# A change to a kernel

A Trainium2 kernel in raw Bass. Each change is traced through the code before it is run; then its result is given, and at the end why.

## The inputs

From the reference program:

~~~python
kernel_name = 'mk_hybrid_d1_jaxref_r8_5a811f'
~~~

The reference program's inputs, by name, type and shape:

~~~text
L0_attn_a_u: float32 [16, 256, 128]
L0_attn_a_w_in: float32 [128, 384]
L0_attn_a_b_in: float32 [384]
L0_attn_a_sf_w: float32 [384, 3]
L0_attn_a_sf_b: float32 [384]
L0_attn_a_f_w1: float32 [3, 64]
L0_attn_a_f_b1: float32 [64]
L0_attn_a_freq1: float32 [64]
L0_attn_a_f_w2: float32 [64, 64]
L0_attn_a_f_b2: float32 [64]
L0_attn_a_freq2: float32 [64]
L0_attn_a_f_w3: float32 [64, 64]
L0_attn_a_f_b3: float32 [64]
L0_attn_a_freq3: float32 [64]
L0_attn_a_f_wout: float32 [64, 128]
L0_attn_a_filt_bias: float32 [128]
L0_attn_a_w_out: float32 [128, 128]
L0_attn_a_b_out: float32 [128]
L0_attn_b_w_attn: float32 [128, 384]
L0_attn_b_w_proj: float32 [128, 128]
L0_ffn_gate_w: float32 [128, 8]
L0_ffn_sh_gate: float32 [128, 256]
L0_ffn_sh_up: float32 [128, 256]
L0_ffn_sh_down: float32 [256, 128]
L0_ffn_rt_gate: float32 [8, 128, 256]
L0_ffn_rt_up: float32 [8, 128, 256]
L0_ffn_rt_down: float32 [8, 256, 128]
~~~

## The kernel

This version passes the check below. Parts that the changes do not touch are left out, as marked.

~~~python
from contextlib import ExitStack
import numpy as np
import concourse.bass as bass
from concourse import mybir
F32 = mybir.dt.float32
BF16 = mybir.dt.bfloat16
I32 = mybir.dt.int32
U32 = mybir.dt.uint32
ALU = mybir.AluOpType
ACT = mybir.ActivationFunctionType
AX = mybir.AxisListType
P = 128
B, L, D = 16, 256, 128
TILES = B * L // P
PAIR = 4
PAIRS = TILES // PAIR
PT = PAIR * P
NF = 512
TAU = NF // P
SB = L // P
FB = NF // 2 // P
HALF = NF // 2
ORDER = 64
E = 8
I = 256
IB = I // P
WE = 2 * I + IB * D
CONSTS = 8
RT = TILES + E - 1
RING = 6
BACK_PARTS = ((1, 7), (1,) * 8)
UP_BANKS = 4
WEIGHT_BUFS = 3
REGION = TILES * P
SORTED = -(-((E - 1) * REGION + RT * P) // (8 * P)) * 8 * P
BLANK_ROWS = 8
# ... lines 37 to 43 stand in the diff
IN_GROUP = HEADS // GROUPS
HC = 32
V_AT = HC - HD
V_N = HEADS * HC + V_AT
LN_EPS = 1e-5
ATT_EPS = 1e-6
NO_TOKEN = TILES * P
ROUND = 1.5 * 2.0 ** 23
TWO_PI_BELOW = 2 * 3.1415925
def packed(columns):
    at, where = 0, {}
    for name, n in columns:
        where[name] = (at, at + n)
        at += n
    return where, at
TABLES, TABLES_N = packed([
    ("identity", P), ("decay", TAU * D), ("dft", TAU * NF), ("inverse_dft", 2 * FB * L),
    ("causal", P), ("own_head", P), ("head_of", HEADS), ("head_in_group", IN_GROUP), ("tie_rank", E),
    ("region_share", E), ("region_start", E), ("tile_numbers", RT), ("tile_starts", RT), ("row_number", 1),
    ("dump_numbers", RT), ("token_numbers", TILES)])
WEIGHTS, WEIGHTS_N = packed([
    ("w_in", 3 * D), ("taps", 9), ("b_in", 3), ("sf_b", 3), ("w_out", D), ("gate_w", E),
    ("sh_gate", I), ("sh_up", I), ("sh_down", IB * D), ("w_attn", 3 * D), ("w_proj", D)])
FILTER, FILTER_N = packed([("f_w2", ORDER), ("f_w3", ORDER), ("f_wout", D), ("f_vectors", 6)])
def shape_constants():
    c = {}
    t = np.linspace(0.0, 1.0, NF)
    w = 2 * np.pi * np.arange(NF) / NF
# ... lines 72 to 102 left out
def hybrid_block(nc, x, weights, filter_weights, f_w1, filt_bias, b_out, rt_gate, rt_up, rt_down,
                 tables, positions, out):
    with ExitStack() as ctx:
# ... lines 106 to 109 left out
        bank = [ctx.enter_context(nc.psum_tensor(f"bank{i}", [P, 512], F32)) for i in range(8)]
# ... lines 111 to 207 left out
        def keep_stats(dve, m, first, n, added, count):
            at = m * TILES + first
            dve.wait_ge(added, count)
            wait(dve, e_aggr, at)
            for j in range(n):
                dve.bn_stats(stats_kept[:, j, :], residual[:, first + j, :]).then_inc(e_bn, 1)
            dve.wait_ge(e_bn, at + n)
            for j in range(n):
                dve.bn_aggr(mean_var[:, first + j, :], stats_kept[:, j, :]).then_inc(e_aggr, 1)
        def kept_rstd(pool, m, first, n):
            at = m * TILES + first
            here = rstd[:, first:first + n]
            pool.wait_ge(e_aggr, at + n)
            pool.tensor_tensor(here, mean_var[:, first:first + n, 1], eps_tile[:, 0:n], ALU.add).then_inc(e_eps, n)
# ... lines 222 to 282 left out
        best = sb("best", [P, PAIR])
        half_top = sb("half_top", [P, 2, PAIR])
        score = sb("score", [P, TILES])
        place_f = sb("place_f", [P, PAIR])
        place = sb("place", [P, TILES], I32)
        zeros = sb("zeros", [P, BLANK_N])[:]
        n_tok = sb("n_tok", [P, E])
        n_tiles = sb("n_tiles", [P, E])
        tile_ends = sb("tile_ends", [P, E])
        base_step = sb("base_step", [P, E])
        left_step = sb("left_step", [P, E])
        blank_at = sb("blank_at", [P, 1])
        cmp_e = sb("cmp_e", [P, RT, E - 1])
        cmp_step = sb("cmp_step", [P, RT, E - 1])
        tile_f = sb("tile_f", [P, RT])
        left = sb("left", [P, RT])
        dump = sb("dump", [P, RT])
        tile_expert = sb("tile_expert", [P, RT], I32)
        tile_base = sb("tile_base", [P, RT], I32)
        silu_sh = sb("silu_sh", [P, IB, PT])
        act_sh = prod[:].rearrange("p (r i) t -> p r i t", r=2)
        normed_of = (normed, *(conv_xv[:, c, :].rearrange("p (j d) -> p j d", j=PAIR) for c in range(2)))
        turn_banks = (bank[1], bank[1])
        logits_bank = (bank[2], bank[0])
        rank_bank = (bank[3], bank[4])
        silu_banks = ((bank[4], bank[6]), (bank[5], bank[7]))
        up_banks = ((bank[5], bank[0]), (bank[6], bank[2]))
        down_banks = (bank[7], bank[3])
# ... lines 311 to 327 stand in the diff
        row_in_t = sb("row_in_t", [P, RING, P])
        row_silu = sb("row_silu", [P, RING, I])
        row_act = sb("row_act", [P, RING, I])
        row_weights = sb("row_weights", [P, WEIGHT_BUFS, 2 * I])
        row_out = sb("row_out", [P, RING, D])
        def normed_at(m, k):
            if m == 1 and k < 2:
                return row_silu[:].rearrange("p r i -> p (r i)")[:, k * PT:(k + 1) * PT]
            return wide[:, k * PT:(k + 1) * PT]
        early_shift = sb("early_shift", [P, EARLY * PAIR])
        e_shift = sem("e_shift")
        e_bn, e_aggr, e_eps, e_rstd = sem("e_bn"), sem("e_aggr"), sem("e_eps"), sem("e_rstd")
        e_normed, e_turned, e_copied = sem("e_normed"), sem("e_turned"), sem("e_copied")
        e_logits = sem("e_logits")
        e_seeded = sem("e_seeded")
        e_route = sem("e_route")
        e_placed = sem("e_placed")
        e_ranked = sem("e_ranked")
        e_score = sem("e_score")
        e_rows = sem("e_rows")
        e_sent = sem("e_sent")
        e_tiles = sem("e_tiles")
        e_up, e_silu, e_act, e_down, e_added = (sem(f"e_{n}") for n in ("up", "silu", "act", "down", "added"))
        row_loaded = [sem(f"row_loaded{r}") for r in range(RING)]
        row_turned, row_copied, row_up = sem("row_turned"), sem("row_copied"), sem("row_up")
        row_silued, row_acted, row_down = sem("row_silued"), sem("row_acted"), sem("row_down")
        row_weighted, row_tokened, row_copied_out = sem("row_weighted"), sem("row_tokened"), sem("row_copied_out")
        row_stored = [sem(f"row_stored{r}") for r in range(RING)]
# ... lines 356 to 362 left out
        def routed_to(step, m, k):
            return len(ROUTE) * (PAIRS * m + k) + ROUTE.index(step) + 1
        def placed_to(step, m, k):
            return len(PLACED) * (PAIRS * m + k) + PLACED.index(step) + 1
# ... lines 367 to 374 left out
        def pipelined(parts, n_items, ring=1, before=None, first=None):
            leads = [lead for lead, _ in parts]
            for n in range(-max(leads) if first is None else first, n_items - min(min(leads), 0)):
# ... lines 378 to 382 left out
        def beside(when, ring=1):
            def part(i, r):
                if i * ring + r in when:
                    when[i * ring + r]()
            return part
# ... lines 388 to 419 left out
        a_qz = sem("a_qz")
# ... lines 421 to 453 left out
        def results(m, first, n):
            if m == 0:
                return rows[:, first:first + n, 0:D]
            return scores_odd[:].rearrange("p (t d) -> p t d", t=TILES)[:, first:first + n, :]
# ... lines 458 to 460 left out
        def routed_io(sp, m):
# ... lines 462 to 471 left out
            for k in range(PAIRS):
# ... lines 473 to 475 left out
        def _(sp):
# ... lines 477 to 492 left out
            for k in range(PAIRS):
                sp.wait_ge(e_summed, B + k + 1)
                sp.dma_start(out_v[:, k * PAIR:(k + 1) * PAIR, :], residual[:, k * PAIR:(k + 1) * PAIR, :]
                             ).then_inc(stored, 16)
            sp.wait_ge(stored, 16 * PAIRS)
# ... lines 498 to 524 left out
        def _(pool):
# ... lines 526 to 552 left out
                if k == 0:
                    pool.wait_ge(weights_loaded, 32)
                pool.wait_ge(ln_c.normed, PAIR * (k + 1))
                here = residual[:, bass.ds(k * PAIR, PAIR), :]
                pool.tensor_tensor(here, here, b_out_all[:].rearrange("p (a d) -> p a d", a=1).to_broadcast(
                    [P, PAIR, D]), ALU.add).then_inc(c_bias, 1)
            pair_rstd, send_rows, result_rows = experts_pool(pool, 0)
            def early_shifts(k):
                if k < EARLY:
                    kept_shift(pool, k)
            def first_send():
                send_rows(0)
            def second_send():
                send_rows(1)
            pipelined([(3, each(norm_rstd_c)), (2, each(out_bias)), (2, each(value)),
                       (1, each(spectrum_sums)), (-1, each(pair_rstd)), (-1, each(early_shifts)),
                       (0, beside({6: first_send, 7: second_send}))], PAIRS)
            for k in range(2, PAIRS):
                send_rows(k)
            result_rows()
            def att_rstd(i, r):
                norm_rstd(pool, ln_a, 2 * i + r)
            def att_qz(i, r):
                b = 2 * i + r
                pool.wait_ge(a_k_sum, b + 1)
                wait(pool, a_values, b - 1)
                pool.tensor_tensor(qz[:, r, :], qk(b)[:, 0:L], k_sum, ALU.mult).then_inc(a_qz, 1)
            def att_by_head(i, r):
# ... lines 581 to 586 stand in the diff
            def clear_future(t):
                def part(i, r):
                    b = 2 * i + r
                    for g in COPIED[t]:
                        n = place_in(COPIED, t, g)
                        pool.wait_ge(a_copied, N_COPIED * b + n + 1)
                        wait(pool, a_cleared, N_COPIED * (b - 1) + n + 1)
                        s = scores[r][:, t, g * IN_GROUP:(g + 1) * IN_GROUP, :]
                        pool.affine_select(out=s, in_=s, compare_op=ALU.is_ge, fill=0.0, base=0,
                                           pattern=[[0, IN_GROUP], [1, P]], channel_multiplier=-1).then_inc(a_cleared, 1)
                return part
            pair_rstd, send_rows, result_rows = experts_pool(pool, 1)
            def rstds(*pairs):
                def part():
                    for k in pairs:
                        pair_rstd(k)
                return part
            def first_send():
                pair_rstd(6)
                send_rows(0)
            def second_send():
                send_rows(1)
            pipelined([(2, att_qz), (3, att_by_head), (2, clear_future(0)), (5, att_rstd), (2, clear_future(1)),
                       (0, beside({10: rstds(0), 11: rstds(1), 12: rstds(2, 3), 13: rstds(4, 5), 14: first_send,
                                   15: second_send}, 2))], B, 2)
            pair_rstd(PAIRS - 1)
            for k in range(2, PAIRS):
                send_rows(k)
# ... lines 615 to 617 left out
        def experts_pe(pe, m):
            def turn(k):
                K = PAIRS * m + k
                pe.wait_ge(e_normed, PAIR * (K + 1))
                wait(pe, e_copied, K)
                if k == 0 and m == 0:
                    pe.wait_ge(c_conv, 3 * PAIRS)
                if k == 0 and m == 1:
                    pe.wait_ge(a_relu, B)
# ... lines 627 to 629 left out
            def gate(k):
                K = PAIRS * m + k
# ... lines 632 to 634 left out
                if m == 1 and k < 3:
                    pe.wait_ge(a_v, B)
                    pe.wait_ge(a_recip_copied, B - 2 + k)
# ... lines 638 to 641 left out
            def rank(k):
                K = PAIRS * m + k
# ... lines 644 to 652 left out
                if k == PAIRS - 1:
# ... lines 654 to 657 left out
            def up_half(k, b):
                K = PAIRS * m + k
                pe.wait_ge(e_copied, K + 1)
                wait(pe, e_act, IB * (K - 1) + b + 1)
                if k == 0 and m == 0:
                    pe.wait_ge(*((c_prod, 4 * PAIRS) if b == 0 else (c_gated, PAIRS)))
                if k == 0 and m == 1 and b == 1:
                    pe.wait_ge(a_y, B)
# ... lines 666 to 668 left out
            def down(k):
                K = PAIRS * m + k
                wait(pe, e_added, K)
                if k == 0 and m == 0:
                    pe.wait_ge(c_added, PAIRS)
                if k == 0 and m == 1:
                    pe.wait_ge(a_added, B)
                for b in range(IB):
                    pe.wait_ge(e_act, IB * K + b + 1)
                    for j in range(PAIR):
                        last = mm(pe, down_bank(m, k)[:, j * P:(j + 1) * P], act_sh[:, K % 2, b, j * P:(j + 1) * P],
                                  shared_down[:, b, :], start=(b == 0 and j == 0), stop=(b == IB - 1),
                                  skip_group_check=True)
                last.then_inc(e_down, 1)
            def up(k):
                up_half(k, 0)
                up_half(k, 1)
            def pairs():
                gate(3)
                turn(4)
                down(0)
                rank(3)
                gate(4)
                up_half(1, 0)
                turn(5)
                up_half(1, 1)
                rank(4)
                gate(5)
                down(1)
                turn(6)
                up_half(2, 0)
                rank(5)
                gate(6)
                up_half(2, 1)
                turn(7)
                down(2)
                rank(6)
                gate(7)
                up(3)
                rank(7)
                down(3)
                for k in range(4, LATER):
                    up(k)
                    down(k)
            def row_turn(n):
# ... lines 714 to 716 left out
                pe.transpose(row_turn_banks[m][n % 2][:, 0:P], row_in[:, r, 0:D], ident).then_inc(row_turned, 1)
            def row_up_(n):
                r, N = slot(m, n), RT * m + n
                pe.wait_ge(row_copied, N + 1)
                pe.wait_ge(row_weighted, N + 1)
                wait(pe, row_acted, N - UP_BANKS + 1)
                if n == UP_BANKS - 1:
                    pe.wait_ge(e_added, PAIRS * m + LATER)
                for b in range(2 * IB):
                    last = mm(pe, row_up_banks[m][n % UP_BANKS][:, b * P:(b + 1) * P],
                              row_weights[:, N % WEIGHT_BUFS, b * P:(b + 1) * P], row_in_t[:, r, :])
                last.then_inc(row_up, 1)
            def row_down_(n):
                r, N = slot(m, n), RT * m + n
                expert = pe.value_load(tile_expert[0:1, n:n + 1], min_val=0, max_val=E - 1)
                pe.wait_ge(row_acted, N + 1)
                wait(pe, row_copied_out, N - 1)
                for b in range(IB):
                    last = mm(pe, row_down_banks[m][n % 2][:, 0:D], row_act[:, r, b * P:(b + 1) * P],
                              experts[:, bass.ds(expert * WE + 2 * I + b * D, D)],
                              start=(b == 0), stop=(b == IB - 1))
                last.then_inc(row_down, 1)
            def row_tiles():
                pe.wait_ge(e_tiles, tabled_to("tile_expert", m))
                pipelined([(3, each(row_turn)), (2, each(row_up_)), (0, each(row_down_))], RT)
                pe.wait_ge(row_acted, RT * (m + 1))
                up(LATER)
                down(LATER)
# ... lines 745 to 751 stand in the diff
                return slice(h * ORDER, (h + 1) * ORDER)
            def filter_first():
                pe.wait_ge(filter_loaded, 48)
                for h in range(2):
                    last = mm(pe, bank[4][half(h), 0:HALF], f_w1_sb[:], positions_sb[:, h * HALF:(h + 1) * HALF])
                last.then_inc(flt_pe, 1)
            def filter_layer(n, w):
                pe.wait_ge(flt_act, n)
                for h in range(2):
                    last = mm(pe, bank[4][half(h), 0:HALF], w[half(h), :], filter_h[half(h), :])
                last.then_inc(flt_pe, 1)
            def filter_out():
                pe.wait_ge(flt_act, 3)
                for h in range(2):
                    for t in range(TAU // 2):
                        last = mm(pe, bank[7 - 2 * h][:, t * D:(t + 1) * D], filter_h[half(h), t * P:(t + 1) * P],
                                  f_wout_sb[half(h), :])
                    last.then_inc(flt_pe, 1)
            def spectrum_blocks():
                return [(c, f, (c * FB + f) * D) for c in range(2) for f in range(FB)]
            def spectrum_of_bias():
                pe.wait_ge(dft_loaded, 16)
                pe.wait_ge(decay_loaded, 32)
                for c, f, at in spectrum_blocks():
                    mm(pe, bank[6][:, at:at + D], dft[0:1, 0, c, f * P:(f + 1) * P], filt_bias_row[:],
                       start=(at == 0), stop=False, skip_group_check=True)
            def spectrum_of(t):
# ... lines 779 to 791 left out
            def turn_value(k):
                pe.wait_ge(c_value, k + 1)
                pe.wait_ge(ln_c.copied, min(k + 2, PAIRS))
# ... lines 795 to 808 left out
            def inverse(k):
                pe.wait_ge(c_spect, 2 * k + 2)
                wait(pe, c_gated, k)
                if k == 0:
                    pe.wait_ge(inverse_loaded, 16)
                    pe.wait_ge(flt, FLT_SPECTRUM)
                    pe.wait_ge(flt_act, FLT_COPIED)
                y = spect_y[:].rearrange("p c (f b d) -> p c f b d", f=FB, b=2)
                for b in range(2):
                    for c in range(2):
                        for f in range(FB):
                            last = mm(pe, bank[6][:, b * L:(b + 1) * L], y[:, c, f, b, :], inverse_dft[:, c, f, :],
                                      start=(c == 0 and f == 0), stop=(c == 1 and f == FB - 1))
                last.then_inc(c_inverse, 1)
            def project_out(k):
                pe.wait_ge(c_gated, k + 1)
                wait(pe, c_added, k)
                if k == 0:
                    pe.wait_ge(weights_loaded, 32)
                for j in range(PAIR):
                    last = mm(pe, bank[7][:, j * P:(j + 1) * P], gated[:, j * P:(j + 1) * P], w_out_sb)
                last.then_inc(c_out, 1)
            def conv_turn(k):
                wait(pe, c_value_copied, k - 1)
                if k == 0:
                    pe.wait_ge(ident_loaded, 16)
                norm_turn(pe, ln_c, k, bank[0])
# ... lines 836 to 842 stand in the diff
                gate(0)
            def second_gate():
                gate(2)
            def second_turn():
                turn(1)
                rank(0)
            def first_shared():
                rank(1)
                up_half(0, 0)
                turn(3)
            def third_gate():
                gate(1)
            def third_turn():
                turn(2)
            filter_first()
            filter_layer(1, f_w2_sb)
            filter_layer(2, f_w3_sb)
            conv_turn(0)
            filter_out()
            project(0)
            spectrum_of_bias()
            for t in range(TAU):
                spectrum_of(t)
                if t == 1:
                    conv_turn(1)
            pipelined([(0, beside({6: first_turn})), (1, each(turn_value)), (2, each(project)),
                       (0, beside({6: first_gate, 7: second_gate})), (0, each(inverse)),
                       (0, beside({6: second_turn, 7: first_shared})), (1, each(forward)), (0, beside({6: third_gate})),
                       (3, each(conv_turn)), (0, each(project_out)), (0, beside({6: third_turn}))], PAIRS, 1,
                      {6: tables_there}, first=-1)
            rank(2)
            up_half(0, 1)
            pe.wait_ge(loaded_experts, 16 * len(expert_loads))
            pairs()
            row_tiles()
# ... lines 878 to 880 left out
            def att_project(i, r):
                b = 2 * i + r
                pe.wait_ge(ln_a.copied, b + 1)
                wait(pe, a_relu, b)
                mm(pe, bank[1][:, 0:L], w_attn_sb[:, 0:D], normed_t[:, 0:L])
                mm(pe, bank[1][:, L:2 * L], w_attn_sb[:, D:2 * D], normed_t[:, 0:L]).then_inc(a_proj, 1)
                for t in range(AT):
                    last = mm(pe, bank[0][:, t * D:(t + 1) * D], normed_t[:, t * P:(t + 1) * P],
                              w_attn_sb[:, 2 * D:3 * D])
                last.then_inc(a_vproj, 1)
            def att_scores(t):
                def part(i, r):
                    b = 2 * i + r
                    pe.wait_ge(a_by_head, IN_GROUP * (b + 1))
                    for g in range(GROUPS):
                        was_b, was_t = (b, 0) if t else (b - 1, 1)
                        if g in MASKED_BY_VECTOR[was_t]:
                            wait(pe, a_masked, N_MASKED * was_b + place_in(MASKED_BY_VECTOR, was_t, g) + 1)
                        else:
                            wait(pe, a_copied, N_COPIED * was_b + place_in(COPIED, was_t, g) + 1)
                        rows_g = slice(HC * g, HC * (g + 1))
                        mm(pe, bank[4 + g][:].rearrange("p (j q) -> p j q", j=IN_GROUP),
                           qk(b)[rows_g, L + t * P:L + (t + 1) * P], q_by_head[rows_g, r, :, t * P:(t + 1) * P]
                           ).then_inc(a_score, 1)
                return part
            def att_turn_keys(i, r):
                b = 2 * i + r
# ... lines 908 to 914 stand in the diff
                pe.wait_ge(a_k_tok, b + 1)
                pe.wait_ge(a_v, b + 1)
                mm(pe, bank[3][:, 2 * P:3 * P].rearrange("p (h e) -> p h e", e=HD), k_tok[:],
                   v_wide[:, b % 3, 0, 0:HEADS * HC].rearrange("p (h c) -> p h c", c=HC)[:, :, V_AT:HC]
                   ).then_inc(a_state_mm, 1)
            def att_den(i, r):
                b = 2 * i + r
                pe.wait_ge(a_qz, b + 1)
                wait(pe, a_y, b)
                for t in range(AT):
                    last = mm(pe, bank[2][:, 2 * P + t * HEADS:2 * P + (t + 1) * HEADS], qz[:, r, t * P:(t + 1) * P],
                              head_of)
# ... lines 927 to 932 stand in the diff
                mm(pe, bank[2][:, P:2 * P], state[:, r, :], qk(b)[:, P:2 * P], stop=False, skip_group_check=True)
                for t in (1, 0):
                    for j in range(IN_GROUP):
                        for g in range(GROUPS):
                            h = g * IN_GROUP + j
                            at = h * HC + V_AT - j * HD
                            last = mm(pe, bank[2][HC * g:HC * (g + 1), t * P:(t + 1) * P],
                                      v_wide[:, b % 3, t, at:at + HC], scores[r][:, t, h, :],
                                      start=False, stop=(j == IN_GROUP - 1), skip_group_check=True)
                last.then_inc(a_values, 1)
            def att_recip(i, r):
                b = 2 * i + r
                pe.wait_ge(a_wide, b + 1)
                pe.wait_ge(a_v, min(b + 3, B))
                if b >= B - 2:
                    pe.wait_ge(e_route, routed_to("is_top", 1, b - (B - 2)))
                for t in range(AT):
                    last = pe.transpose(bank[0][:, (2 + t) * P:(3 + t) * P], den_wide[:, t * P:(t + 1) * P], ident)
                last.then_inc(a_recip, 1)
            def att_out(i, r):
                b = 2 * i + r
                pe.wait_ge(a_y, b + 1)
                pe.wait_ge(a_state, min(b + 2, B))
# ... lines 956 to 962 stand in the diff
                return lambda: gate(k)
            def opening():
                rank(0)
                up_half(0, 0)
                gate(2)
                turn(3)
                rank(1)
            def closing():
                up_half(0, 1)
                rank(2)
# ... lines 973 to 981 stand in the diff
            def keep(k):
                K = PAIRS * m + k
                act.wait_ge(e_turned, K + 1)
                copy(act, normed_at(m, k), turn_banks[m][:]).then_inc(e_copied, 1)
            def scale_rows(k):
                K = PAIRS * m + k
                act.wait_ge(e_route, routed_to("top", m, k))
                act.activation(half_top[:, K % 2, :], top[:, K % 2, :], ACT.Tanh, scale=0.5).then_inc(e_score, 1)
                act.wait_ge(e_score, 2 * K + 1)
                act.activation(score[:, k * PAIR:(k + 1) * PAIR], half_top[:, K % 2, :], ACT.Identity,
                               bias=held[:, 13:14], scale=0.5).then_inc(e_score, 1)
                act.wait_ge(e_score, 2 * K + 2)
                for j in range(PAIR):
                    t = k * PAIR + j
                    act.activation(rows[:, t, 0:D], normed_of[k % NORMED_BUFS][:, j, :], ACT.Identity,
                                   bias=held[:, 15:16], scale=score[:, t:t + 1]).then_inc(e_rows, 1)
            def silu_half(k, b):
                K = PAIRS * m + k
                act.wait_ge(e_up, IB * K + b + 1)
                wait(act, e_act, IB * (K - 1) + b + 1)
                act.activation(silu_sh[:, b, :], silu_bank(m, k, b)[:], ACT.Silu).then_inc(e_silu, 1)
            def shared_silu(k):
                silu_half(k, 0)
                silu_half(k, 1)
            def silu_table():
                act.wait_ge(const_made, CONSTS)
                act.activation(held[:, 14:15], held[:, 15:16], ACT.Silu)
            def pairs():
# ... lines 1010 to 1025 left out
                for k in range(4, LATER):
                    shared_silu(k)
            def row_copy(n):
# ... lines 1029 to 1031 left out
                copy(act, row_in_t[:, r, :], row_turn_banks[m][n % 2][:, 0:P]).then_inc(row_copied, 1)
            def row_silu_(n):
# ... lines 1034 to 1036 left out
                act.activation(row_silu[:, r, :], row_up_banks[m][n % UP_BANKS][:, 0:I], ACT.Silu).then_inc(row_silued, 1)
# ... lines 1038 to 1042 left out
            def row_tiles():
                pipelined([(3, each(row_copy)), (2, each(row_silu_)), (0, each(row_result))], RT)
                for k in range(LATER, PAIRS):
                    shared_silu(k)
            return silu_table, keep, scale_rows, silu_half, pairs, row_tiles
        @block.scalar
        def _(act):
# ... lines 1050 to 1096 left out
            silu_table, keep, scale_rows, silu_half, pairs, row_tiles = experts_act(act, 0)
            def early_apply(k):
                act.wait_ge(e_shift, 2 * k + 2)
                if k == 0:
                    act.wait_ge(ln_c.turned, PAIRS)
                else:
                    act.wait_ge(c_value, PAIRS)
# ... lines 1104 to 1130 left out
            pipelined([(0, beside({6: second_apply})), (1, each(copy_value)), (1, beside({0: copy_spectrum})),
                       (2, each(tap2)), (3, each(conv_apply)), (3, each(copy_normed)),
                       (0, beside({5: first_apply, 6: third_apply, 7: first_silu}))], PAIRS, 1, first=-1)
            silu_half(0, 1)
            pairs()
            row_tiles()
# ... lines 1137 to 1182 left out
            def att_recip_copy(i, r):
                b = 2 * i + r
                act.wait_ge(a_recip, b + 1)
                act.wait_ge(ln_a.turned, min(b + 4, B))
                wait(act, a_y, b)
                copy(act, recip, bank[0][:, L:2 * L]).then_inc(a_recip_copied, 1)
            silu_table, keep, scale_rows, silu_half, pairs, row_tiles = experts_act(act, 1)
# ... lines 1190 to 1200 left out
            pipelined([(1, att_wide), (4, att_apply), (2, att_scores_copy(0)), (1, att_recip_copy),
                       (0, beside({12: keeps(0), 13: keeps(1), 14: opening, 15: closing}, 2)), (4, att_normed),
                       (2, att_scores_copy(1)), (2, att_k), (4, att_features), (4, att_v),
                       (0, beside({13: first_scale}, 2))], B, 2, {13: silu_table})
            pairs()
            row_tiles()
        def experts_dve(dve, m):
# ... lines 1208 to 1212 left out
            def apply_kept(k):
                K = PAIRS * m + k
# ... lines 1215 to 1230 left out
            def choose(k):
                K = PAIRS * m + k
# ... lines 1233 to 1249 left out
            def find_place(k):
                K = PAIRS * m + k
                dve.wait_ge(e_ranked, K + 1)
                rank = rank_bank[m][:, 0:PE_TILES].rearrange("p (t e) -> p t e", e=E)
                placed_step("place_of", k, dve.tensor_tensor(r_a[:], rank, chosen[:, K % 2, 1:PAIR + 1, :], ALU.mult))
# ... lines 1255 to 1294 left out
            def gate_up(k, b):
                K = PAIRS * m + k
                dve.wait_ge(e_silu, IB * K + b + 1)
                wait(dve, e_down, K - 1)
                dve.tensor_tensor(act_sh[:, K % 2, b, :], silu_sh[:, b, :], up_bank(m, k, b)[:], ALU.mult
                                  ).then_inc(e_act, 1)
            def add_shared(k):
                dve.wait_ge(e_down, PAIRS * m + k + 1)
                here = residual[:, k * PAIR:(k + 1) * PAIR, :]
                dve.tensor_tensor(here, here, down_bank(m, k)[:].rearrange("p (j d) -> p j d", j=PAIR), ALU.add
                                  ).then_inc(e_added, 1)
            def pairs():
                choose(3)
                gate_up(0, 1)
                apply_kept(5)
                find_place(3)
                choose(4)
                apply_kept(6)
                add_shared(0)
                gate_up(1, 0)
                gate_up(1, 1)
                find_place(4)
                choose(5)
                apply_kept(7)
                add_shared(1)
                gate_up(2, 0)
                find_place(5)
                choose(6)
                gate_up(2, 1)
                find_place(6)
                choose(7)
                add_shared(2)
                gate_up(3, 0)
                find_place(7)
                gate_up(3, 1)
                tile_experts()
                tile_bases()
                gate_up(4, 0)
# ... lines 1333 to 1345 stand in the diff
                wait(dve, row_down, N - RING + 1)
                dve.tensor_tensor(row_act[:, r, :], row_silu[:, r, :], row_up_banks[m][n % UP_BANKS][:, I:2 * I], ALU.mult
                                  ).then_inc(row_acted, 1)
            def row_expert(n):
                N = RT * m + n
                e = dve.value_load(tile_expert[0:1, n:n + 1], min_val=0, max_val=E - 1)
                wait(dve, row_up, N - WEIGHT_BUFS + 1)
                dve.tensor_scalar(row_weights[:, N % WEIGHT_BUFS, :], experts[:, bass.ds(e * WE, 2 * I)], 1.0, None,
                                  ALU.mult).then_inc(row_weighted, 1)
            def row_numbers(n):
                r = slot(m, n)
                dve.wait_ge(row_loaded[r], 16 * (uses(m, n) + 1))
                wait(dve, row_stored[r], 16 * uses(m, n))
                dve.tensor_tensor(row_token[:, r:r + 1], row_in[:, r, D:D + 1], dump[:, n:n + 1], ALU.max
                                  ).then_inc(row_tokened, 1)
            def row_tiles():
                pipelined([(3, lambda i, r: row_expert(i) if i >= WEIGHT_BUFS else None), (2, each(row_gate_up)),
                           (2, each(row_numbers))], RT)
                gate_up(LATER, 0)
                gate_up(LATER, 1)
                add_shared(LATER)
                gate_up(LATER + 1, 0)
            return apply_kept, choose, find_place, gate_up, add_shared, pairs, row_tiles
        def add_routed(dve, m, first, n):
            part = part_of(m, first // PAIR)
            dve.wait_ge(e_back[m][part], 16 * BACK_PARTS[m][part])
            here = residual[:, first:first + n, :]
            dve.wait_ge(e_added, PAIRS * m + first // PAIR + 1)
            dve.tensor_tensor(here, here, results(m, first, n), ALU.add).then_inc(e_summed, 1)
        @block.vector
        def _(dve):
# ... lines 1377 to 1448 left out
            def gate(k):
# ... lines 1450 to 1467 left out
            apply_kept, choose, find_place, gate_up, add_shared, pairs, row_tiles = experts_dve(dve, 0)
# ... lines 1469 to 1477 left out
            def second_place():
                find_place(1)
                gate_up(0, 0)
# ... lines 1481 to 1489 left out
            pipelined([(3, each(conv_stats_in)), (2, each(short_conv)), (0, beside({6: first_choice, 7: third_choice})),
                       (0, each(gate)), (0, beside({6: first_place, 7: second_place})),
                       (1, beside({0: first_frequency})), (1, each(products)), (0, beside({6: second_choice})),
                       (0, each(add_conv)), (0, each(conv_stats))], PAIRS, 1, {6: tables_there}, first=-1)
            apply_kept(4)
            find_place(2)
            pairs()
            row_tiles()
            def att_in(i, r):
                b = 2 * i + r
                add_routed(dve, 0, b * AT, AT)
# ... lines 1501 to 1526 left out
                return part
            def att_state(i, r):
                b = 2 * i + r
                dve.wait_ge(a_state_mm, b + 1)
                wait(dve, a_values, b - 1)
                dve.tensor_tensor(state[:, r, :], bank[3][:, 2 * P:3 * P], own_head, ALU.mult).then_inc(a_state, 1)
            def att_den(i, r):
                b = 2 * i + r
                dve.wait_ge(a_den_mm, b + 1)
                wait(dve, a_y, b)
                dve.tensor_scalar(den[:], bank[2][:, 2 * P:2 * P + AT * HEADS], ATT_EPS, None, ALU.add
                                  ).then_inc(a_den, 1)
                dve.wait_ge(a_den, 2 * b + 1)
                dve.reciprocal(den[:], den[:]).then_inc(a_den, 1)
            def att_divide(i, r):
                b = 2 * i + r
                dve.wait_ge(a_values, b + 1)
                dve.wait_ge(a_recip_copied, b + 1)
                wait(dve, a_out, b - 1)
                dve.tensor_tensor(att_yt[:, r, :], bank[2][:, 0:L], recip, ALU.mult).then_inc(a_y, 1)
            def att_add(i, r):
                b = 2 * i + r
                dve.wait_ge(a_out, b + 1)
                here = residual[:, bass.ds(b * AT, AT), :]
                dve.tensor_tensor(here, here, bank[3][:, 0:AT * D].rearrange("p (t d) -> p t d", t=AT), ALU.add
                                  ).then_inc(a_added, 1)
            def att_stats(i, r):
                keep_stats(dve, 1, (2 * i + r) * AT, AT, a_added, 2 * i + r + 1)
# ... lines 1555 to 1562 stand in the diff
                apply_kept(0)
            def first_choice():
                apply_kept(1)
                choose(0)
            def second_choice():
                choose(1)
                apply_kept(2)
            def third_apply():
                apply_kept(3)
            def third_choice():
                find_place(0)
                gate_up(0, 0)
                choose(2)
                find_place(1)
            def third_place():
                find_place(2)
                apply_kept(4)
            pipelined([(1, att_den), (1, att_state), (4, att_shift), (3, att_feature_sum), (2, att_mask(0)), (0, att_add),
# ... lines 1581 to 1594 stand in the diff
FLT_LAYER = 3
FLT_LAYERS = 3 * FLT_LAYER + 1
FLT_SPECTRUM = FLT_LAYERS + 2 + 2
FLT_COPIED = 6
def kernel(L0_attn_a_u, L0_attn_a_w_in, L0_attn_a_b_in, L0_attn_a_sf_w, L0_attn_a_sf_b, L0_attn_a_f_w1,
           L0_attn_a_f_b1, L0_attn_a_freq1, L0_attn_a_f_w2, L0_attn_a_f_b2, L0_attn_a_freq2, L0_attn_a_f_w3,
           L0_attn_a_f_b3, L0_attn_a_freq3, L0_attn_a_f_wout, L0_attn_a_filt_bias, L0_attn_a_w_out,
           L0_attn_a_b_out, L0_attn_b_w_attn, L0_attn_b_w_proj, L0_ffn_gate_w, L0_ffn_sh_gate, L0_ffn_sh_up,
           L0_ffn_sh_down, L0_ffn_rt_gate, L0_ffn_rt_up, L0_ffn_rt_down):
    import concourse.bacc as bacc
    from concourse.bass_utils import run_bass_kernel_spmd
    def thirds(a):
        return np.asarray(a).reshape(3, P, -1).transpose(1, 0, 2).reshape(P, -1)
    by_name = {
        "w_in": L0_attn_a_w_in, "taps": thirds(L0_attn_a_sf_w), "b_in": thirds(L0_attn_a_b_in),
        "sf_b": thirds(L0_attn_a_sf_b), "w_out": L0_attn_a_w_out, "gate_w": L0_ffn_gate_w,
        "sh_gate": L0_ffn_sh_gate, "sh_up": L0_ffn_sh_up,
        "sh_down": np.asarray(L0_ffn_sh_down).reshape(IB, P, D).transpose(1, 0, 2).reshape(P, IB * D),
        "w_attn": L0_attn_b_w_attn, "w_proj": L0_attn_b_w_proj}
    vectors = np.stack([np.asarray(v) for v in (L0_attn_a_f_b1, L0_attn_a_freq1, L0_attn_a_f_b2,
                                                L0_attn_a_freq2, L0_attn_a_f_b3, L0_attn_a_freq3)], 1)
    tables, positions = shape_constants()
    arrays = {
        "x": L0_attn_a_u,
        "weights": np.concatenate([np.asarray(by_name[name]) for name in WEIGHTS], 1),
        "filter_weights": np.tile(np.concatenate([np.asarray(L0_attn_a_f_w2), np.asarray(L0_attn_a_f_w3),
                                                  np.asarray(L0_attn_a_f_wout), vectors], 1), (2, 1)),
        "f_w1": L0_attn_a_f_w1, "filt_bias": L0_attn_a_filt_bias, "b_out": L0_attn_a_b_out,
# ... lines 1623 to 1628 left out
    out = nc.dram_tensor("out", (B, L, D), F32, kind="ExternalOutput").ap()
    hybrid_block(nc, *args, out)
    return run_bass_kernel_spmd(nc, [arrays], core_ids=[0]).results[0]["out"]
~~~

## The check

Each version is built for the chip and then run in the instruction-level simulator with its race detector on. The run must end, and the outputs must be finite and agree with the reference within bounds. A version can fail by a data race, a semaphore race, a deadlock, NaN or inf, wrong values, a read of memory that it has not written, or a refusal by the build. The simulator fills memory that was never written with NaN and refuses most reads of bytes that still belong to an earlier tile.

## Change 1, to the kernel above

~~~diff
--- before.py
+++ after.py
@@ -37,7 +37,7 @@
 BLANK_N = BLANK_ROWS * (D + 1)
 PE_TILES = PAIR * E
 NORMED_BUFS = 3
-LATER = PAIRS - 2
+LATER = PAIRS - 3
 EARLY = 3
 HEADS, HD = 16, 8
 GROUPS = 4
@@ -311,17 +311,17 @@
         row_turn_banks = ((bank[1], bank[2]), (bank[0], bank[1]))
         row_up_banks = ((bank[3], bank[4], bank[0], bank[7]), (bank[4], bank[5], bank[2], bank[3]))
         row_down_banks = ((bank[5], bank[6]), (bank[6], bank[7]))
-        def later(first, second, k, b):
-            return (first if k == LATER else second)[b]
+        def later(of_pair, k, b):
+            return of_pair[k - LATER][b]
         def silu_bank(m, k, b):
             r, d = row_up_banks[m], row_down_banks[m]
-            return later((r[3], r[0]), (r[2], d[0]), k, b) if k >= LATER else silu_banks[m][b]
+            return later(((r[3], r[0]), (r[2], d[0]), (r[1], d[0])), k, b) if k >= LATER else silu_banks[m][b]
         def up_bank(m, k, b):
             t, r, d = row_turn_banks[m], row_up_banks[m], row_down_banks[m]
-            return later((t[0], r[1]), (d[1], r[3]), k, b) if k >= LATER else up_banks[m][b]
+            return later(((t[0], r[1]), (d[1], r[3]), (d[1], r[3])), k, b) if k >= LATER else up_banks[m][b]
         def down_bank(m, k):
             if k >= LATER:
-                return row_turn_banks[m][1] if k == LATER else row_up_banks[m][0]
+                return row_up_banks[m][0] if k == LATER + 1 else row_turn_banks[m][1]
             return down_banks[m]
         row_in = sb("row_in", [P, RING, D + 1])
         row_token = sb("row_token", [P, RING], I32)
@@ -581,6 +581,8 @@
                 b = 2 * i + r
                 pool.wait_ge(a_qk, b + 1)
                 wait(pool, a_score, AT * GROUPS * (b - 1))
+                if b == 1:
+                    pool.wait_ge(e_down, PAIRS)
                 for j in range(IN_GROUP):
                     pool.tensor_scalar(q_by_head[:, r, j, :], qk(b)[:, 0:L], head_in_group[:, j:j + 1], 1.0,
                                        ALU.mult, ALU.mult).then_inc(a_by_head, 1)
@@ -745,7 +747,11 @@
                 pe.wait_ge(row_copied_out, RT * (m + 1))
                 up(LATER + 1)
                 down(LATER + 1)
-            return turn, gate, rank, up_half, pairs, row_tiles
+            def last_up():
+                up(LATER + 2)
+            def last_down():
+                down(LATER + 2)
+            return turn, gate, rank, up_half, pairs, row_tiles, last_up, last_down
         @block.tensor
         def _(pe):
             def half(h):
@@ -836,7 +842,7 @@
             def tables_there():
                 pe.wait_ge(const_made, CONSTS)
                 pe.wait_ge(tables_loaded, 16)
-            turn, gate, rank, up_half, pairs, row_tiles = experts_pe(pe, 0)
+            turn, gate, rank, up_half, pairs, row_tiles, last_up, last_down = experts_pe(pe, 0)
             def first_turn():
                 turn(0)
             def first_gate():
@@ -908,7 +914,7 @@
                 wait(pe, a_added, b - 1)
                 wait(pe, a_state, b)
                 if b == 0:
-                    pe.wait_ge(e_added, PAIRS)
+                    pe.wait_ge(e_added, PAIRS - 1)
                 pe.transpose(bank[3][:, 3 * P:4 * P], qk(b)[:, L:L + P], ident).then_inc(a_k_turned, 1)
             def att_state(i, r):
                 b = 2 * i + r
@@ -927,6 +933,8 @@
                 last.then_inc(a_den_mm, 1)
             def att_values(i, r):
                 b = 2 * i + r
+                if b == 0:
+                    pe.wait_ge(e_added, PAIRS)
                 pe.wait_ge(a_masked, N_MASKED * (b + 1))
                 pe.wait_ge(a_cleared, N_COPIED * (b + 1))
                 pe.wait_ge(a_state, b + 1)
@@ -956,7 +964,8 @@
                 for t in range(AT):
                     last = mm(pe, bank[3][:, t * D:(t + 1) * D], att_yt[:, r, t * P:(t + 1) * P], w_proj_sb)
                 last.then_inc(a_out, 1)
-            turn, gate, rank, up_half, pairs, row_tiles = experts_pe(pe, 1)
+            beside_batches = {-4: last_up, -2: last_down}
+            turn, gate, rank, up_half, pairs, row_tiles, last_up, last_down = experts_pe(pe, 1)
             def turns(k):
                 return lambda: turn(k)
             def gates_at(k):
@@ -973,9 +982,11 @@
             pipelined([(2, att_scores(0)), (0, att_out), (1, att_recip), (4, att_turn), (1, att_values), (2, att_scores(1)),
                        (2, att_turn_keys), (0, beside({12: gates_at(0), 13: gates_at(1), 14: opening, 15: closing}, 2)),
                        (4, att_project), (2, att_state), (2, att_den),
-                       (0, beside({11: turns(0), 12: turns(1), 13: turns(2)}, 2))], B, 2)
+                       (0, beside({11: turns(0), 12: turns(1), 13: turns(2)}, 2))], B, 2, beside_batches)
             pairs()
             row_tiles()
+            last_up()
+            last_down()
         def copy(act, out_, in_):
             return act.activation(out_, in_, ACT.Copy)
         def experts_act(act, m):
@@ -1333,13 +1344,10 @@
                 add_shared(3)
                 gate_up(4, 1)
                 row_expert(0)
-                gate_up(5, 0)
                 add_shared(4)
-                gate_up(5, 1)
                 row_expert(1)
                 row_expert(2)
                 blank_table()
-                add_shared(5)
             def row_gate_up(n):
                 r, N = slot(m, n), RT * m + n
                 dve.wait_ge(row_silued, N + 1)
@@ -1555,8 +1563,12 @@
             last_gate_up, last_add = gate_up, add_shared
             def later_gate_up():
                 last_gate_up(LATER + 1, 1)
+                last_gate_up(LATER + 2, 0)
             def later_add():
                 last_add(LATER + 1)
+                last_gate_up(LATER + 2, 1)
+            def last_pair_add():
+                last_add(LATER + 2)
             apply_kept, choose, find_place, gate_up, add_shared, pairs, row_tiles = experts_dve(dve, 1)
             def first_apply():
                 dve.wait_ge(ln_a.turned, B)
@@ -1581,14 +1593,19 @@
                        (5, att_in), (0, att_stats), (3, att_k_sum), (0, beside({14: third_apply}, 2)), (1, att_divide),
                        (2, att_mask(1)), (0, beside({11: first_apply, 12: first_choice, 13: second_choice,
                                                      14: third_choice, 15: third_place}, 2))],
-                      B, 2, {-4: later_gate_up, -3: later_add})
+                      B, 2, {-4: later_gate_up, -3: later_add, -1: last_pair_add})
             pairs()
             row_tiles()
             add_routed(dve, 1, 0, PAIR)
             gate_up(LATER + 1, 1)
             add_routed(dve, 1, PAIR, PAIR)
             add_shared(LATER + 1)
-            for k in range(2, PAIRS):
+            gate_up(LATER + 2, 0)
+            add_routed(dve, 1, 2 * PAIR, PAIR)
+            gate_up(LATER + 2, 1)
+            add_routed(dve, 1, 3 * PAIR, PAIR)
+            add_shared(LATER + 2)
+            for k in range(4, PAIRS):
                 add_routed(dve, 1, k * PAIR, PAIR)
 THIRDS = (1, 2, 0)
 EDGE_STEPS = 7
~~~

### Trace

1. The hunks in order.
 - `LATER` goes from 6 to 5, so pairs 5, 6 and 7 are the late ones.
 - The bank functions take three entries. For m=0, silu banks are k5 (7,3), k6 (0,5), k7 (4,5). Up banks are k5 (1,4), k6 (6,7), k7 (6,7). Down banks are k5 2, k6 3, k7 2.
 - The Pool's `att_by_head` gains `e_down >= 8` at b=1.
 - PE gains `last_up` and `last_down`, both returned. For m=0 they are placed by `{-4: last_up, -2: last_down}`, and for m=1 they follow `row_tiles`.
 - `att_turn_keys` now waits for `e_added >= 7` at b=0, and `att_values` for 8.
 - DVE `pairs` drops pair 5. Pair 7's gates and add go to n=-4, -3 and -1, and for m=1 into the tail.

2. Names and counts. Every unpack of `experts_pe` takes eight values. `beside_batches` captures the m=0 functions before the rebinding, so pair 7 of m=0 runs at PE n=-4 and n=-2. The body of `pipelined` is left out; its printed range starts at `-max(leads)`, which is -4 on PE and -5 on DVE. Both dictionaries fit those ranges. ACT's `for k in range(LATER, PAIRS): shared_silu(k)` now covers 5, 6 and 7 by itself.

3. Row tiles of m=0. `row_up_` at n=3 waits for `e_added >= 5` and writes bank 7, which is `down_banks[0]`. The last add there is `add_shared(4)`, which makes `e_added` 5. Pair 4 used banks 4, 6, 5 and 0, and `down(4)` waited for `e_act >= 10`, so those reads ended before the row matmuls. The smaller count is the right one.

4. Does pair 7 deadlock?
 - PE ends `row_tiles` with `down(6)`, needing `e_act` 13 and 14. DVE gives 13 at the end of its `row_tiles` and 14 from `last_gate_up(LATER + 1, 1)`, first in the n=-4 entry.
 - PE `up_half(7,0)` waits for `e_act >= 13` and `up_half(7,1)` for 14. Both are met without pair 7.
 - ACT `silu_half(7,0)` needs `e_up` 15 and `e_act` 13. DVE `gate_up(7,0)` then needs `e_silu` 15 and `e_down` 6, and `down(5)` makes that six.
 - At n=-3 DVE does `add_shared(6)` on `e_down` 7, then `gate_up(7,1)` on `e_silu` 16.
 - PE `down(7)` at n=-2 needs `e_added` 7 and `e_act` 15 and 16. The Pool's wait for `e_down` 8 stands at its n=-2, and PE reaches that count before its n=-2 batch work.

 No cycle shows in the printed lines.

5. Banks written by `last_up`. Half 0 writes banks 4 and 6. Bank 6 held pair 6's up half 0, read by the gate that gives 13. Half 1 writes 5 and 7; for pair 6 half 1, bank 7 was read by the gate that gives 14, and that gate follows the silu read of bank 5. Bank 4 also served row tiles, whose last read is covered by the `row_acted` wait in `row_tiles`. These hand-offs are ordered.

6. Could attention projection disturb a late pair? `att_project(0)` at n=-4 writes banks 1 and 0. Bank 1 held pair 5's up half 0, and bank 0 pair 6's silu half 0. PE's `e_act >= 13` in `last_up` lies after both reads. `att_scores` for b=0 writes banks 4 to 7 at n=-2, after `down(7)` has waited for `e_act` 16; the gates there follow the silu reads. That closes banks 0, 1 and 4 to 7.

7. Bank 3. `down(6)` leaves its result there until `add_shared(6)`. PE `att_turn_keys(0)` waits for `e_added >= 7`, exactly that add, and `att_state(0)` comes after it in the list. Pair 7 does not use bank 3, so lowering 8 to 7 is sound for bank 3.

8. Bank 2 is the new tenant: `down_bank(0, 7)` is `row_turn_banks[0][1]`, which is bank 2, columns 0 to 511. DVE reads all 512 in `add_shared(7)`, placed at n=-1. What writes bank 2 next? The guard sits in `att_values` at b=0, lead 1, so at n=-1. But the PE list also has `(2, att_den)`, so `att_den(0)` runs at n=-2, after `last_down` and before `att_values(0)`. It issues matmuls into `bank[2][:, 2 * P + t * HEADS:2 * P + (t + 1) * HEADS]`, columns 256 to 287.

9. Is `att_den(0)` held back in some other way? Its waits are `pe.wait_ge(a_qz, b + 1)`, value 1, and `wait(pe, a_y, b)`, value 0, already met. `a_qz` 1 comes from Pool `att_qz(0)` at n=-2, first in the Pool's list, ahead of the new `e_down` wait. It needs `a_k_sum >= 1`, from DVE `att_k_sum(0)` with lead 3, hence n=-3. So `a_qz` can be 1 before DVE reaches n=-1.

10. Could an earlier PE wait at n=-2 imply `e_added` 8? `att_turn_keys(0)` asks for 7. `att_scores(1)` for b=0 asks for masks and copies of tile 0; DVE's `att_mask(0)` has lead 2, so n=-2, before the add. `att_project(2)` asks for `a_relu >= 2` and `ln_a.copied >= 3`, lead-4 work. `att_state(0)` asks for `a_k_tok` and `a_v` of batch 0. No printed wait reaches DVE's n=-1 entry. The first one asking for `e_added` 8 is in `att_values(0)`, behind `att_den(0)` in the queue.

11. The result of that gap. DVE's read of bank 2 is ordered after `down(7)` by `e_down` 8, but PE's next write to the bank is not ordered after that read. The bytes overlap: columns 256 to 287 belong to j=2 of the pair, tile 30. Even disjoint columns would collide, because the Trainium skill's PSUM page says a TensorE write and a VectorE read in one bank and quadrant at once raise `PSUM_COLLISION`. If the write lands first, tile 30's residual also takes denominators in place of shared-expert sums.

12. Remaining places. `q_by_head` with r=0 at b=0 follows `a_qk`, whose projection is issued after `down(6)`, and the Trainium skill's TensorE page states that matmuls complete in program order. Its r=1 slot waits for `e_down` 8. The m=1 tail issues gate 6, add 6, gate 7 halves and add 7 in the order PE and ACT need, and nothing follows on bank 1.

13. Weighing. Step 8 gives two unordered accesses to bank 2, present on every schedule because no wait joins them. Wrong values are only a possible consequence, ranked below it. A hang does not appear. The forecast is that the race detector stops this version at PE's `att_den(0)` against DVE's `add_shared(7)` in bank 2.

Verdict before the run: it fails with a data race (chance of passing: 5 in 100).

### Result

The version failed with a data race.

~~~text
PsumBankConflict: PSUM bank conflict (core 0): PE WRITE(bank2) and the earlier DVE READ(bank2) both use PSUM bank 2, partitions 0-31, and nothing orders them: the earlier instruction is DVE instruction #562 and engine PE is only synchronized with DVE instructions through #554.
Prior Instruction I-11473 : DVE TensorTensor wait:S[e_down]>=8 out=[dt.float32@residual_set+3584:[[4096, 128], [1, 512]]] in=[dt.float32@residual_set+3584:[[4096, 128], [1, 512]], dt.float32@bank2_set:[[512, 128], [1, 512]]] op=AluOpType.add  update:S[e_added]++1
Current Instruction I-4893 :  PE Matmult wait:S[a_qz]>=1 out=[dt.float32@bank2_set+256:[[512, 128], [1, 16]]] in=[dt.float32@tables_sb_set+3968:[[4162, 128], [1, 16]], dt.float32@value_c_set:[[512, 128], [1, 128]]] start_tensor_calc=True stop_tensor_calc=True tile_size=(128, 128) tile_position=(0, 0) 
~~~

## Trying a fix

Steps 8 to 11 found it: PE's I-4893 is att_den(0)'s 16-column write to bank2, waiting only for a_qz >= 1, and DVE's I-11473 is pair 7's add. The wait for e_added 8 must stand before PE's first bank 2 write, so it moves from att_values to att_den.

~~~diff
--- before.py
+++ after.py
@@ -926,4 +926,6 @@
             def att_den(i, r):
                 b = 2 * i + r
+                if b == 0:
+                    pe.wait_ge(e_added, PAIRS)
                 pe.wait_ge(a_qz, b + 1)
                 wait(pe, a_y, b)
@@ -934,6 +936,4 @@
             def att_values(i, r):
                 b = 2 * i + r
-                if b == 0:
-                    pe.wait_ge(e_added, PAIRS)
                 pe.wait_ge(a_masked, N_MASKED * (b + 1))
                 pe.wait_ge(a_cleared, N_COPIED * (b + 1))
~~~

Pair 7's read of bank 2 now precedes PE's denominator write, and att_values follows in PE order. The new risk is a deadlock: DVE must finish n=-2 before its add at n=-1. Its masks there need scores that PE issues before att_den(0), which stands last in PE's n=-2 list, so no cycle shows. A second fault hidden in left-out lines or the m=1 tail remains possible, but its printed bank hand-offs are ordered. Chance of passing: 87 in 100.

The patched version passed the check.

The pass bears out the cause and the forecast: no deadlock came, and no hidden fault showed in the m=1 tail or elsewhere. It covers the simulator only, since the patched version was not run on a chip. The patch cures the fault with a real order and keeps the change. It gives up an overlap: `att_den(0)`, and PE's n=-1 `att_scores(0)` work queued ahead of `att_values(0)`, now wait for pair 7's add.

## Why change 1 failed

The rule is that a TensorE write and a VectorE read in one PSUM bank and quadrant need an order between them; it comes from the message and the Trainium skill's PSUM page, which step 11 names. Before the change, pair 6 held bank 2 and `down(7)` waited for `e_added` 7, while pair 7 sat in bank 3, guarded by `att_turn_keys` with `e_added` 8. A chip would be harmed when the two accesses overlap, or when the write lands before the read (not run).

The trace in hindsight. The forecast was right. Steps 8 to 11 decided it, and the offset 256 with 16 columns is t=0 of the columns 256 to 287 counted there. Recounted, `e_act` 13 to 16, `e_down` 6 to 8, `e_added` 5, 7 and 8, the leads and tile 30 agree with the code. The order of side work before batch work at one n in steps 4, 6 and 8, and in the deadlock argument of the fix, rests on the left-out body of `pipelined`; the memory behind `q_by_head` in step 12 and the lead-4 producers in step 10 are also left out. The trace named no second fault. The patched version's pass supports its closure of deadlock and of banks 0, 1 and 3 to 7 in the simulator.

To carry over. When a change moves a late result into another PSUM bank, list every later writer of that bank in queue order and check that a wait, direct or through other engines, orders the last read before the first of them, not merely before the best-known one.
